# A change to a kernel

A Trainium2 kernel in raw Bass. Each change is traced through the code before it is run; then its result is given, and at the end why.

## The inputs

The reference program's inputs, by name, type and shape:

~~~text
x: float32 [32, 64, 512]
ctx_1024: float32 [32, 64, 128]
mask_SxS2_ff0: float32 [64, 64]
L0_attn_Wq_d: float32 [512, 12]
L0_attn_bq_d: float32 [12]
L0_attn_W_qk: float32 [12, 128]
L0_attn_b_qk: float32 [128]
L0_attn_Wkv_d: float32 [512, 4]
L0_attn_bkv_d: float32 [4]
L0_attn_Wv_u: float32 [4, 512]
L0_attn_bv_u: float32 [512]
L0_attn_Wo: float32 [512, 512]
L0_attn_bo: float32 [512]
L0_ffn_W_up: float32 [512, 512]
L0_ffn_gate_w: float32 [4, 512]
L0_ffn_expert_bias: float32 [4]
L0_ffn_lora_A: float32 [4, 8, 512]
L0_ffn_lora_B: float32 [4, 512, 8]
L1_attn_up_w: float32 [128, 512]
L1_attn_gate_w: float32 [128, 512]
L1_attn_local_point: float32 [128]
L1_attn_local_approx_output: float32 [512, 128]
L1_attn_fuse_weight: float32 [512, 128, 6]
L1_attn_discount_factor: float32 [6]
L1_attn_ffn_gate_w: float32 [1248, 512]
L1_attn_ffn_up_w: float32 [1248, 512]
L1_attn_ffn_down_w: float32 [512, 1248]
L1_xattn_Wq: float32 [64, 64]
L1_xattn_Wk: float32 [64, 64]
L1_xattn_Wv: float32 [64, 64]
L1_xattn_Wskip: float32 [64, 64]
L1_ffn_gate_w: float32 [512, 8]
L1_ffn_up_w: float32 [512, 1024]
L1_ffn_down_w: float32 [1024, 512]
L1_ffn_fc1_w: float32 [512, 256]
L1_ffn_fc2_w: float32 [256, 512]
L1_ffn_expert_w: float32 [256, 256]
L1_ffn_ln_gamma: float32 [512]
L1_ffn_ln_beta: float32 [512]
~~~

## The kernel

This version passes the check below. Parts that the changes do not touch are left out, as marked.

~~~python
import math
from contextlib import ExitStack
import concourse.bass as bass
from concourse import mybir
F32 = mybir.dt.float32
F16 = mybir.dt.float16
BF16 = mybir.dt.bfloat16
ALU = mybir.AluOpType
ACT = mybir.ActivationFunctionType
AX = mybir.AxisListType
NSEQ, S, D = 32, 64, 512
TOK = NSEQ * S
NT = TOK // 128
KB = D // 128
NC = 4
TC = NT // NC
CH = 128 * TC
EPS = 1e-5
H = 32
# ... lines 20 to 24 left out
WS = 2.0 ** 8
# ... lines 26 to 64 left out
def wait_apart(eng, sem, value, marks):
    eng.wait_ge(sem, value)
    eng.sem_inc(marks, 1)
# ... lines 68 to 72 left out
        last = nc.tensor.transpose(ps[:, 128 * k:128 * k + 128], xn[:, 128 * k:128 * k + 128], held.ident[:])
# ... lines 74 to 110 left out
def update_tile(v, nc, held, c, i, ready, x_sum, scale, read, marks, credit=1):
# ... lines 112 to 116 left out
def stats_tile(v, nc, held, c, i, read, read_at, marks):
    apart, stats = marks
# ... lines 119 to 128 left out
def soft_unit(nc, v, sems, bufs, u, slot, credit=0):
    s_ready, top_ready, t_ready, sub_ready = sems
    p_s, top, prob = bufs
    scores = p_s[:, 2 * slot:2 * slot + 2, :].rearrange("p b (h k) -> p (b h) k", k=S)
# ... lines 133 to 142 left out
def transpose_unit(nc, pe, held, sems, p_t, prob, u, slot):
    exp_ready, pt_ready, t_ready = sems
# ... lines 145 to 152 left out
def high_pt(nc, act, sems, pt, p_t, u, slot, credit=0):
    t_ready, v_ready, pt_high = sems
# ... lines 155 to 164 left out
def stage_a(nc, held, a):
    with ExitStack() as es:
        def sb(name, shape, dt=F32):
            return es.enter_context(nc.sbuf_tensor("a_" + name, shape, dt))
        def sem(name):
            held.used_up.append(nc.alloc_semaphore("a_" + name))
            return held.used_up[-1]
        def pb(name, shape):
            return es.enter_context(nc.psum_tensor("a_" + name, shape, F32))
# ... lines 174 to 176 left out
        bd = held.bd
# ... lines 178 to 186 left out
        pt = [sb("pt_high", [128, 3, 2, D], F16), sb("pt_low", [128, 3, 2, D], F16)]
# ... lines 188 to 193 left out
        wv_bd = spare[:, 4 * D:4 * D + 512].rearrange("p (o h d) -> p o h d", o=4, h=H)
        bv_rep = spare[:, 4 * D + 512:4 * D + 1024].rearrange("p (o n) -> p o n", o=4)
        sel_wv = spare[:, 4 * D + 1024:4 * D + 1152].rearrange("p (o h) -> p o h", o=4)
        bvo = spare[0:2, 4 * D + 1536:5 * D + 1536]
# ... lines 198 to 213 left out
        p_st = pb("p_st", [128, 2, D])
        p_v = pb("p_v", [128, D])
        p_m = pb("p_m", [128, D])
        p_f = pb("p_f", [128, 2, D])
        vb_clear, xn_ready, tr_ready, xt_ready, lat_ready, kf_ready, kh_ready, keys_ready, bd_ready, vt_ready, \
# ... lines 219 to 221 left out
            fold_ready, wvo_read, y_high, y_low, growth_ready, growth_exp, delta_ready, par_v, masks_ready, next_clear, kt_in, cd_in, next_high, next_ks, next_low, next_vb, par_a, par_b, par_c = (sem(n) for n in (
# ... lines 223 to 234 left out
        last = {4: ("Y", NC - 1, 0), 6: ("P", NC - 1, 0), 7: ("Y", NC - 1, 1)}
# ... lines 236 to 238 left out
        after = {N: [("P", NC - 1, 1), ("Y", NC - 1, 2)], N + 1: [("P", NC - 1, 2)]}
# ... lines 240 to 254 left out
        held.rs_steps = 4 * NC - 2
# ... lines 256 to 259 left out
        with nc.Block() as block:
            @block.sync
            def _(sp):
# ... lines 263 to 267 left out
                def spread(c):
                    sp.wait_ge(keys_ready, c + 1)
                    sp.wait_ge(bd_clear, 2)
                    if c >= 2:
                        sp.wait_ge(st_ready, 2 * TC * (c - 1))
                    for h in range(2, 8):
                        for r in range(3):
                            p = slice(32 * r + DL * h, 32 * r + DL * h + DL)
                            fetch(bd[p, c % 2, :, h, :], keys[p, :].rearrange("p (b k) -> p b k", k=S), bd_in)
# ... lines 277 to 308 left out
            def _(pool):
# ... lines 310 to 358 left out
                def rstd_next(c):
                    tiles = slice(TC * c, TC * c + TC)
                    pool.wait_ge(stats, TC * (c + 1))
                    nc.gpsimd.tensor_scalar(held.ve[:, tiles], held.mv[:, tiles, 1], EPS, None,
                                            ALU.add).then_inc(held.rs_ready, 1)
                    pool.wait_ge(held.rs_ready, 2 * NC + 2 * c + 1)
                    nc.gpsimd.tensor_tensor(held.rstd[:, tiles, 0], held.ve[:, tiles], held.mhalf[:, tiles],
                                            ALU.pow).then_inc(held.rs_ready, 1)
# ... lines 367 to 422 left out
            def _(v):
                made = 0
# ... lines 425 to 428 left out
                def stats_x(c):
                    v.wait_ge(x_in[c], 16)
                    for i in range(TC):
                        nc.vector.bn_stats(xst[:, i, :], held.X[:, TC * c + i, :]).then_inc(x_stats, 1)
# ... lines 433 to 436 left out
                def norm(c, i):
                    v.wait_ge(held.rs_ready, 2 * c + 2)
                    if TC * c + i >= 2:
                        v.wait_ge(tr_ready, TC * c + i - 1)
                    norm_tile(nc, held, xn[:, i % 2, :], TC * c + i).then_inc(xn_ready, 1)
# ... lines 442 to 451 left out
                def spread(c, heads):
                    v.wait_ge(keys_ready, c + 1)
                    v.wait_ge(bd_clear, 1 + c % 2)
                    if c >= 2:
                        v.wait_ge(st_ready, 2 * TC * (c - 1))
                    for h in heads:
                        nc.vector.tensor_scalar(bd[0:PR, c % 2, :, h, :], keys[0:PR, :].rearrange("p (b k) -> p b k", k=S),
                                                held.mask_a[:, h:h + 1], None, ALU.mult).then_inc(bd_ready, 1)
                def values(c):
                    v.wait_ge(vt_ready, c + 1)
                    v.wait_ge(vb_clear, 4)
                    if c >= 2:
                        v.wait_ge(v_ready, 2 * TC * (c - 1))
# ... lines 465 to 468 left out
                    for h in range(2):
                        r = slice(64 * h, 64 * h + 64)
                        v.wait_ge(vb_high, 2 * c + h + 1)
                        nc.vector.tensor_tensor(vb[1][r, c % 2, :, h, 0:DL], vt[r], vb[0][r, c % 2, :, h, 0:DL],
                                                ALU.subtract).then_inc(vb_ready, 1)
# ... lines 474 to 476 left out
                    nc.vector.scalar_tensor_tensor(qs[r, c % 2, g, :], bank(("Q", c, g))[r], 1.0 / WS,
                                                   qs[r, c % 2, g, :], ALU.mult, ALU.subtract).then_inc(q_low, 1)
                def peak(n):
                    v.wait_ge(s_ready, n + 1)
                    if n >= 2:
                        v.wait_ge(m_ready, n - 1)
                    nc.vector.tensor_reduce(top[:, n % 2, :], p_s[:].rearrange("p b (h k) -> p (b h) k", k=S),
                                            AX.X, ALU.max).then_inc(top_ready, 1)
                def norm_z(t):
                    c, i = t // TC, t % TC
                    sums = p_v[:, 0:2 * UH * (DL + 1)].rearrange("p (s h n) -> p s h n", s=2, n=DL + 1)
                    v.wait_ge(v_ready, 2 * t + 2)
                    nc.vector.reciprocal(rec[:], sums[:, :, :, DL]).then_inc(rec_ready, 1)
                    if c:
                        v.wait_ge(zt_ready, c)
                    v.wait_ge(rec_ready, t + 1)
                    nc.vector.tensor_tensor(z[:, i, :, :, :], sums[:, :, :, 0:DL],
                                            rec[:].rearrange("p s (h a) -> p s h a", a=1)
                                            .broadcast_to([128, 2, UH, DL]), ALU.mult).then_inc(z_ready, 1)
# ... lines 496 to 499 left out
                def update(c, i):
                    t = TC * c + i
                    v.wait_ge(o_ready, t + 1)
                    nc.vector.scalar_tensor_tensor(held.X[:, t, :], bank(("P" if c == NC - 1 else "O", c, i)), 1.0 / (AS * WS),
                                                   held.X[:, t, :], ALU.mult, ALU.add).then_inc(x_read, 1)
                def measure(c, i):
                    t = TC * c + i
                    v.wait_ge(x_read, t + 1)
                    nc.vector.bn_stats(held.st[:, i, :], held.X[:, t, :]).then_inc(bn_ready, 1)
                    v.wait_ge(bn_ready, t + 1)
                    nc.vector.bn_aggr(held.mv[:, t, :], held.st[:, i, :]).then_inc(stats, 1)
# ... lines 511 to 520 left out
                def latent_weights():
# ... lines 522 to 529 left out
                    nc.vector.tensor_scalar(held.kq_bias[:], kq_raw, held.ident[:, 96 + 2 * QL:97 + 2 * QL], AS,
                                            ALU.add, ALU.mult).then_inc(wkq_ready, 1)
                def query_weights():
                    qr = slice(96, 97 + 2 * QL)
                    step(nc.vector.tensor_scalar(wqk_s[qr, :, :], wqk_raw[qr, :, :], WS, None, ALU.mult))
                    v.wait_ge(cast, made)
# ... lines 536 to 541 left out
                    v.wait_ge(cast, made)
# ... lines 543 to 546 left out
                def spread_wv():
                    v.wait_ge(par_v, 32)
                    v.wait_ge(pat, 13)
                    for o in range(4):
                        nc.vector.tensor_tensor(
                            wv_bd[:, o, :, :], wv_t[:, o:o + 1, :].broadcast_to([128, H, DL]),
                            sel_wv[:, o, :].rearrange("p (h a) -> p h a", a=1).broadcast_to([128, H, DL]),
                            ALU.mult).then_inc(wv_ready, 1)
                def spread_bv():
                    for o in range(4):
# ... lines 557 to 572 stand in the diff
                                                   ALU.mult, ALU.subtract).then_inc(wvo_read, 1)
                def make_onehot():
                    v.wait_ge(par_c, 160)
                    v.wait_ge(pat, 17)
                    step(nc.vector.tensor_reduce(held.mask_b[:], sel_b, AX.X, ALU.add))
                    step(nc.vector.tensor_reduce(mask_top, mask4, AX.X, ALU.max))
                    for m in (0, 64):
                        step(nc.vector.tensor_tensor(held.onehot[:, m:m + 64], held.ident[:, 0:64], held.ident[:, 64:128],
                                                     ALU.add))
                    v.wait_ge(cast, made)
                    nc.vector.tensor_scalar(held.mask_bs[:], held.mask_b[:], AS, None, ALU.mult).then_inc(masks_ready, 1)
                    step(nc.vector.tensor_scalar(mask4, mask4, mask_top, DH ** 0.5 * XS * AS, ALU.subtract, ALU.mult))
                def make_masks():
                    v.wait_ge(cast, made)
                    step(nc.vector.tensor_copy(held.mk01[:], mask4))
                    v.wait_ge(cast, made)
                    step(nc.vector.tensor_tensor(mask_rest, mask4, held.mk01[:], ALU.subtract))
                    v.wait_ge(cast, made)
                    step(nc.vector.tensor_copy(held.mk01[64:128, :], mask_rest[64:128, :]))
                    step(nc.vector.tensor_copy(held.mk2[:], mask_rest))
                    v.wait_ge(cast, made)
# ... lines 594 to 619 left out
                        low_y(0)
                def after_peak(c, j):
# ... lines 622 to 630 stand in the diff
                            make_masks()
                        if j == 5:
                            make_rest()
                    if j == (6 if c == 0 else 1) and c + 2 < NC:
                        norm(c + 2, 0)
                        norm(c + 2, 1)
                    if j == 7 and c + 2 < NC:
                        norm(c + 2, 2)
                        norm(c + 2, 3)
# ... lines 640 to 647 left out
                    if more and 3 <= j < 5:
                        spread(c + 1, range(j - 3, j - 2))
# ... lines 650 to 653 left out
                nc.vector.memset(bd[0:96, 0, :, :, :], 0.0).then_inc(bd_clear, 1)
                v.wait_ge(pat, 9)
                step(nc.vector.tensor_reduce(held.mask_a[:], sel_a, AX.X, ALU.add))
                step(nc.vector.tensor_reduce(sel_q, held.ident[:, 96 + QL:96 + 2 * QL], AX.X, ALU.add))
                step(nc.vector.tensor_reduce(held.sel_low[:], held.ident[:, 32:64], AX.X, ALU.add))
                nc.vector.tensor_copy(held.ident16[:], held.ident[:]).then_inc(id_ready, 1)
# ... lines 660 to 665 stand in the diff
                spread_wv()
                for i in range(TC):
                    norm(0, i)
# ... lines 669 to 687 stand in the diff
                    if n + 1 < N:
                        peak(n + 1)
# ... lines 690 to 704 left out
                v.wait_ge(stats, NT)
            @block.scalar
            def _(act):
# ... lines 708 to 722 left out
                def high_query(c, g):
# ... lines 724 to 726 left out
                    nc.scalar.activation(qs[0:PR, c % 2, g, :], bank(("Q", c, g))[0:PR], ACT.Copy,
                                         scale=1.0 / WS).then_inc(q_high, 1)
# ... lines 729 to 759 left out
                def expo(n):
                    act.wait_ge(st_ready, n + 1)
                    if n >= 2:
                        act.wait_ge(pt_ready, n - 1)
                    nc.scalar.activation(ex[:, n % 2, :, :], p_st[:], ACT.Exp,
                                         scale=DL ** -0.5 / (AS * AS)).then_inc(exp_ready, 1)
                def high_p(n):
                    act.wait_ge(exp_ready, n + 1)
                    if n >= 3:
                        act.wait_ge(v_ready, n - 2)
                    nc.scalar.activation(pt[0][:, n % 3, :, :], ex[:, n % 2, :, :], ACT.Copy).then_inc(pt_high, 1)
# ... lines 771 to 775 left out
                def high_weights(q):
                    part = slice(PC * q, PC * q + PC)
                    act.wait_ge(wc_in, 16)
                    nc.scalar.activation(held.wc_hi[:, part], raw[:, q, :], ACT.Copy, scale=WS).then_inc(wc_high, 1)
# ... lines 780 to 822 left out
            def _(pe):
                def claim(use):
# ... lines 825 to 831 left out
                    if kind == "V":
                        pe.wait_ge(vb_ready, 2 * c + 2)
# ... lines 834 to 867 left out
                        last = nc.tensor.matmul(bank(("Q", c, g))[0:PR],
                                                w[0:KQ, g, :, :].rearrange("p a n -> p (a n)"), keys[0:KQ, :],
                                                start=w is held.wqk[0], stop=w is held.wqk[1])
                    last.then_inc(q_ready, 1)
                def turn_z(c):
                    pe.wait_ge(z_ready, TC * c + TC)
# ... lines 874 to 882 left out
                def output(c, i):
                    pe.wait_ge(zt_low, c + 1)
                    pe.wait_ge(wvo_read, 4)
# ... lines 886 to 896 left out
                def turn_y(i):
                    pe.wait_ge(z_ready, TC * (NC - 1) + i + 1)
# ... lines 899 to 903 left out
                                                    held.ident[r, r], start=True, stop=True)
                    last.then_inc(zt_ready, 1)
# ... lines 906 to 912 stand in the diff
                def fold_bvo(os):
                    pe.wait_ge(wv_ready, 8)
                    for o in os:
                        nc.tensor.matmul(p_st[:, 1, :], bv_rep[:, o, :], wo[:, o, :], start=o == 0, stop=False)
                    if 3 in os:
                        nc.tensor.matmul(p_st[:, 1, :], held.ones[0:1, :], bo, start=False, stop=True).then_inc(fold_ready, 1)
                def front(use):
                    kind, c, i = use
                    claim(use)
# ... lines 922 to 937 left out
                def scores(n):
                    c, i, slot = n // 8, n % 8 // 2, n % 2
                    if c:
                        pe.wait_ge(bd_in, 288 * c)
                    pe.wait_ge(bd_ready, 8 + 2 * c)
                    pe.wait_ge(q_low, 4 * c + 2 * slot + 2)
                    if n:
                        pe.wait_ge(top_ready, n)
                    for gi in range(2):
                        for s in range(2):
                            at = 128 * i + 64 * s
                            last = nc.tensor.matmul(p_s[64 * s:64 * s + 64, gi, :],
                                                    qs[0:PR, c % 2, 2 * slot + gi, at:at + 64],
                                                    bd[0:PR, c % 2, 2 * i + s, :, :].rearrange("p h k -> p (h k)"),
                                                    start=True, stop=True)
                    last.then_inc(s_ready, 1)
# ... lines 954 to 961 left out
                def keep_warm(times):
                    for _ in range(times):
                        nc.tensor.matmul(p_m[0:96, :], held.ident16[:, 0:96],
                                         held.ident16[:].rearrange("p (a n) -> p a n", a=1).broadcast_to([128, 4, 128]),
                                         start=True, stop=True)
                def scores_t(n):
                    c, i, slot = n // 8, n % 8 // 2, n % 2
# ... lines 969 to 975 stand in the diff
                        at = 128 * i + 64 * s
                        for hp in range(4):
                            last = nc.tensor.matmul(p_st[:, s, 128 * hp:128 * hp + 128],
                                                    bd[:, c % 2, 2 * i + s, 2 * hp:2 * hp + 2, :]
# ... lines 980 to 982 left out
                    last.then_inc(st_ready, 1)
                def attend(n):
# ... lines 985 to 990 stand in the diff
                        for hp in range(4):
                            at = (DL + 1) * (UH * s + 8 * slot + 2 * hp)
                            last = mm3(nc, p_v[:, at:at + 2 * (DL + 1)],
# ... lines 994 to 996 left out
                    last.then_inc(v_ready, 1)
                pe.wait_ge(id_ready, 1)
                keep_warm(EARLY_WARM)
# ... lines 1000 to 1018 stand in the diff
                    if n == 7:
                        keep_warm(6)
                    if n + 1 < N:
                        scores(n + 1)
                    if n in TAIL:
                        keep_warm(TAIL[n])
                    if n >= 2:
# ... lines 1026 to 1031 stand in the diff
                            keep_warm(3)
                        for use in chunk_uses(n // 8, n % 8):
                            front(use)
                        keep_warm(WAITS.get(n, light(n // 8, n % 8)))
                    else:
                        for use in after[n]:
                            if use == ("P", NC - 1, 2):
                                keep_warm(5)
                            front(use)
# ... lines 1041 to 1048 left out
def part_b(nc, held, a, es):
    p = Part()
    if True:
        def sb(name, shape, dt=F32):
            return es.enter_context(nc.sbuf_tensor("b_" + name, shape, dt))
        def sem(name):
            return held.sems.enter_context(nc.semaphore("b_" + name))
# ... lines 1056 to 1058 left out
        kt, bd, ks, cd, vb = held.b_kt, held.b_bd, held.b_ks, held.b_cd, held.b_vb
        top = sb("top", [128, 2, UH], BF16)
        prob = held.wf_hi[:, 0:8 * D].bitcast(F32).rearrange("p (b h k) -> p b h k", b=2, h=UH)
        pt = [w[:, 8 * D:12 * D].rearrange("p (b q n) -> p b q n", b=2, q=2) for w in (held.wf_hi, held.wf_lo)]
        rec = sb("rec", [128, 2, UH])
        o = held.wf_lo[:, 0:4 * D].bitcast(F32).rearrange("p (b k q h d) -> p b k q h d", b=2, k=KB, q=4, h=2)
        p_s, p_t, p_x, p_v = held.p_up, held.p_y[:, 0:2, :], held.p_y[:, 2, :], held.p_y[:, 3, :]
        vb_ready, xn_ready, tr_ready, hi_ready, xt_ready, bd_high, bd_ready, ks_ready, \
            s_ready, top_ready, sub_ready, exp_ready, t_ready, pt_high, pt_ready, v_ready, rec_ready, \
            z_ready, x_ready, bn_ready, stats, nm_ready = (sem(n) for n in (
                "vb_ready", "xn_ready", "tr_ready", "hi_ready",
                "xt_ready", "bd_high", "bd_ready", "ks_ready", "s_ready", "top_ready", "sub_ready", "exp_ready", "t_ready",
                "pt_high", "pt_ready", "v_ready", "rec_ready", "z_ready", "x_ready", "bn_ready", "stats", "nm_ready"))
        kt_in = [sem(f"kt_in_{b}") for b in range(2)]
        cd_in = [sem(f"cd_in_{b}") for b in range(2)]
        VB = 5
        VW = 8
        ctx_b = a["ctx"].rearrange("(b k) n -> k b n", k=S)
        rs_at = held.rs_steps = held.rs_steps + 2
        held.rs_c = rs_at
        held.rs_steps += 2 * NC
        held.b_done = v_ready, VW + N
        held.b_outputs = z_ready, N
        if True:
            def sync(sp):
                def fetch(c, i):
# ... lines 1085 to 1094 left out
                    sp.wait_ge(vb_ready, VB * t + VB)
# ... lines 1096 to 1103 left out
            def gpsimd(pool):
                late = slice(NT - TC, NT)
                nc.gpsimd.tensor_scalar(held.ve[:, late], held.mv[:, late, 1], EPS, None, ALU.add).then_inc(held.rs_ready, 1)
# ... lines 1107 to 1110 left out
                nc.gpsimd.tensor_tensor(held.nmr[:], held.mv[:, :, 0], held.rstd[:, :, 0], ALU.mult).then_inc(nm_ready, 1)
                pool.wait_ge(nm_ready, 1)
                nc.gpsimd.tensor_scalar(held.nmr[:], held.nmr[:], -1.0, None, ALU.mult).then_inc(nm_ready, 1)
                pool.sem_inc(vb_ready, 3 * VB)
                pool.sem_inc(bd_ready, 5)
                def tile(c, i, fresh):
                    t, b = TC * c + i, i % 2
                    for h in range(2):
                        wait_apart(pool, vb_ready if h == 0 else bd_ready, VB * t + 2 * VB if h == 0 else 2 * t + 4,
                                   held.apart)
                        wait_apart(pool, ks_ready, 2 * t + h + 1, held.apart)
                        wait_apart(pool, bd_high, 2 * t + h + 1, held.apart)
# ... lines 1123 to 1126 left out
                    made = VB * t + 2 * VB
                    if fresh:
                        wait_apart(pool, cd_in[b], 32 * (TC // 2 * c + i // 2), held.apart)
                    wait_apart(pool, bd_ready, 2 * t + 5, held.apart)
                    nc.gpsimd.tensor_scalar(cd[:, b, :, :], cd[:, b, :, :], AS, None, ALU.mult).then_inc(vb_ready, 1)
                    wait_apart(pool, vb_ready, made + 1, held.apart)
                    wait_apart(pool, v_ready, 2 * t + 2, held.apart)
                    halves = [(slice(64 * h, 64 * h + 64), h) for h in range(2)]
                    part = slice(2 * i, 2 * i + 2)
                    for r, h in halves:
                        nc.gpsimd.tensor_copy(vb[0][r, part, :, h, 0:DH],
                                              cd[r, b, :, :].rearrange("p b (g d) -> p b g d", g=G8)
                                              ).then_inc(vb_ready, 1)
                    for r, h in halves:
                        wait_apart(pool, vb_ready, made + 2 + h, held.apart)
# ... lines 1142 to 1147 stand in the diff
                def rstd_next(c):
                    tiles = slice(TC * c, TC * c + TC)
                    pool.wait_ge(stats, TC * c + TC)
                    pool.wait_ge(vb_ready, VB * (min(TC * c + 2 * TC, NT) + 2))
                    rstd_steps(nc, pool, held, tiles, held.rs_c + 2 * c)
                    pool.wait_ge(held.rs_ready, held.rs_c + 2 * c + 2)
                    nc.gpsimd.tensor_tensor(held.nmr[:, tiles], held.mv[:, tiles, 0], held.rstd[:, tiles, 0],
                                            ALU.mult).then_inc(held.nmr_ready, 1)
                    pool.wait_ge(held.nmr_ready, 2 * c + 1)
                    nc.gpsimd.tensor_scalar(held.nmr[:, tiles], held.nmr[:, tiles], -1.0, None,
                                            ALU.mult).then_inc(held.nmr_ready, 1)
                for c in range(1, NC):
                    for i in range(TC):
                        tile(c, i, True)
                    rstd_next(c - 1)
                rstd_next(NC - 1)
            def vector(v):
                def norm(t):
                    norm_tile(nc, held, xn[:, t % 2, :], t).then_inc(xn_ready, 1)
                def low_x(t):
# ... lines 1168 to 1171 left out
                def peak(n):
                    slot = n % 2
                    v.wait_ge(s_ready, n + 1)
                    if n >= 2:
                        v.wait_ge(sub_ready, n - 1)
                    nc.vector.tensor_reduce(top[:, slot, :],
                                            p_s[:, 2 * slot:2 * slot + 2, :].rearrange("p b (h k) -> p (b h) k", k=S),
                                            AX.X, ALU.max, negate=True).then_inc(top_ready, 1)
                def low_p(n):
                    low_pt(nc, v, pt_high, pt_ready, pt, p_t, n, n % 2)
                def norm_o(n):
                    slot, t = n % 2, n // 2
                    sums = p_v[:, 0:2 * KB * VC].rearrange("p (k q n) -> p k q n", k=KB, n=DH + 1)
                    v.wait_ge(v_ready, VW + n + 1)
# ... lines 1186 to 1191 stand in the diff
                        rec[:, slot, :].rearrange("p (k q a) -> p k q a", k=KB, a=1).broadcast_to([128, KB, 4, DH]),
                        ALU.mult).then_inc(z_ready, 1)
                def add(t):
                    v.wait_ge(z_ready, 2 * t + 2)
                    nc.vector.tensor_tensor(held.X[:, t, :], held.X[:, t, :],
                                            o[:, t % 2, :, :, :, :].rearrange("p k q h d -> p (k q h d)"),
                                            ALU.add).then_inc(x_ready, 1)
                def measure(t):
                    v.wait_ge(x_ready, t + 1)
                    nc.vector.bn_stats(held.st[:, t % TC, :], held.X[:, t, :]).then_inc(bn_ready, 1)
                    v.wait_ge(bn_ready, t + 1)
                    nc.vector.bn_aggr(held.mv[:, t, :], held.st[:, t % TC, :]).then_inc(stats, 1)
                norm(0)
                norm(1)
                low_x(0)
                low_x(1)
                for n in range(-2, N + 2):
                    if n >= N - 2:
                        norm_o(n - 2)
                    if 0 <= n < N:
# ... lines 1212 to 1218 stand in the diff
                        p.c.low(v, 1)
                    if n == N - 1:
                        p.c.gate(v, 0)
                    if n + 2 < N:
# ... lines 1223 to 1230 stand in the diff
                    act.wait_ge(nm_ready, 2)
                    act.wait_ge(tr_ready, t - 1)
                    nc.scalar.activation(xn[:, t % 2, :], held.X[:, t, :], ACT.Identity, bias=held.nmr[:, t:t + 1],
                                         scale=held.rstd[:, t, 0:1]).then_inc(xn_ready, 1)
# ... lines 1235 to 1262 left out
                def high_p(n):
                    if n >= 2:
                        act.wait_ge(v_ready, VW + n - 1)
                    for b in range(2):
                        act.wait_ge(t_ready, 2 * n + b + 1)
                        nc.scalar.activation(pt[0][:, n % 2, b, :], p_t[:, b, :], ACT.Copy, scale=PS).then_inc(pt_high, 1)
# ... lines 1269 to 1296 left out
            def tensor(pe):
                pe.sem_inc(v_ready, VW)
# ... lines 1299 to 1303 left out
                def scores(n):
                    slot, t = n % 2, n // 2
                    pe.wait_ge(xt_ready, t + 1)
                    pe.wait_ge(bd_ready, 2 * t + 5)
                    if n >= 2:
                        pe.wait_ge(exp_ready, n - 1)
                    banks = (2 * slot, 2 * slot + 1)
                    for r in banks:
                        nc.tensor.matmul(p_s[:, r, :], held.onehot[:],
                                         held.mk01[:].rearrange("p (a k) -> p a k", a=1).broadcast_to([128, 8, S]),
                                         start=True, stop=False)
                    for q, r in enumerate(banks):
                        half = slice(64 * q, 64 * q + 64)
                        nc.tensor.matmul(p_s[:, r, :], held.onehot[half, :],
                                         held.mk2[half, :].rearrange("p (a k) -> p a k", a=1).broadcast_to([64, 8, S]),
                                         start=False, stop=False)
                    for k in range(KB):
                        for term, (x, w) in enumerate(((xt[0], bd[0]), (xt[0], bd[1]), (xt[1], bd[0]))):
                            for s in range(2):
                                seq = slice(128 * (t % TC) + 64 * s, 128 * (t % TC) + 64 * s + 64)
                                for r in banks:
                                    pair = slice(32 * r, 32 * r + 32)
                                    last = nc.tensor.matmul(p_s[64 * s:64 * s + 64, r, 128 * k:128 * k + 128],
                                                            x[pair, k, seq], w[pair, :, k, seq],
                                                            start=False, stop=k == KB - 1 and term == 2)
                    last.then_inc(s_ready, 1)
# ... lines 1330 to 1338 left out
                def turn_p(n):
                    pe.wait_ge(exp_ready, n + 1)
                    for q in range(2):
                        if n:
                            pe.wait_ge(pt_ready, 2 * n + q - 1)
# ... lines 1344 to 1348 left out
                def attend(n):
                    slot, t = n % 2, n // 2
                    pe.wait_ge(pt_ready, 2 * n + 2)
                    pe.wait_ge(vb_ready, VB * t + 3 * VB)
                    if n:
                        pe.wait_ge(z_ready, n)
# ... lines 1355 to 1363 left out
                def keep_warm(times):
                    for _ in range(times):
                        nc.tensor.matmul(p_v, held.ident16[:],
                                         held.ident16[:].rearrange("p (a n) -> p a n", a=1).broadcast_to([128, 4, 128]),
                                         start=True, stop=True)
# ... lines 1369 to 1393 left out
def part_c(nc, held, a, es):
    def sb(name, shape, dt=F32):
        return es.enter_context(nc.sbuf_tensor("c_" + name, shape, dt))
    def sem(name):
        return held.sems.enter_context(nc.semaphore("c_" + name))
# ... lines 1399 to 1412 left out
    xn_ready, t_ready, hi_ready, xt_ready, aux_ready, gated, zp_ready, zt_ready, zh_ready, zl_ready, zc_ready, ident_ready, lora_hi, \
        lora_lo, out_ready, updated, stats = (sem(n) for n in (
# ... lines 1415 to 1419 left out
    held.rs_d = held.rs_steps - 2 * NC
    p = Part()
    p.stats, p.updated, p.zp_ready, p.xt_ready = stats, updated, zp_ready, xt_ready
# ... lines 1423 to 1463 left out
    def measure(v, t):
        stats_tile(v, nc, held, t // TC, t % TC, updated, t + 1, (held.apart, stats))
# ... lines 1466 to 1490 left out
    def norm(act, t):
        act.wait_ge(held.nmr_ready, 2 * (t // TC) + 2)
        if t >= 2:
            act.wait_ge(t_ready, t - 1)
        nc.scalar.activation(xn[:, t % 2, :], held.X[:, t, :], ACT.Identity, bias=held.nmr[:, t:t + 1],
                             scale=held.rstd[:, t, 0:1]).then_inc(xn_ready, 1)
# ... lines 1497 to 1591 left out
    p.low, p.norm, p.trans, p.high, p.aux, p.main, p.gate = low, norm, trans, high, aux, main, gate
    p.gpsimd, p.vector, p.scalar, p.tensor = gpsimd, vector, scalar, tensor
    return p
def part_d(nc, held, a, es, c_part):
    if True:
        def sb(name, shape, dt=F32):
            return es.enter_context(nc.sbuf_tensor(name, shape, dt))
        def sem(name):
            return held.sems.enter_context(nc.semaphore("d_" + name))
# ... lines 1601 to 1605 left out
        xn_ready, t_ready, hi_ready, xt_ready, up_ready, terms_in, sg_ready, keep_ready, val_ready, \
            hh_ready, h_ready, down_done, y_ready, y_read, stats = (sem(n) for n in (
# ... lines 1608 to 1622 left out
        if True:
# ... lines 1624 to 1667 left out
            def vector(v):
# ... lines 1669 to 1678 left out
                def norm(c, i):
                    if i == 0:
                        v.wait_ge(held.rs_ready, held.rs_e)
                    v.wait_ge(t_ready, TC * c + i + 1)
                    norm_tile(nc, held, xn[:, i % 2, :], TC * c + i).then_inc(xn_ready, 1)
# ... lines 1684 to 1746 left out
                def add(i):
                    t = NT - TC + i
                    v.wait_ge(y_ready, t + 1)
                    nc.vector.scalar_tensor_tensor(held.X[:, t, :], p_y[:, i, :], 1.0 / (HS * WS), held.X[:, t, :],
                                                   ALU.mult, ALU.add).then_inc(y_read, 1)
                def measure(i):
                    stats_tile(v, nc, held, NC - 1, i, y_read, NT - TC + i + 2, (held.apart, stats))
# ... lines 1754 to 1894 left out
def part_e(nc, held, a, es):
    M = 128
    NJ = 2 * KB
    XB = 6
    def sb(name, shape, dt=F32):
        return es.enter_context(nc.sbuf_tensor("e_" + name, shape, dt))
    def sem(name):
        return held.sems.enter_context(nc.semaphore("e_" + name))
# ... lines 1903 to 1931 left out
    held.rs_e = held.rs_steps
# ... lines 1933 to 1977 left out
    def norm(v, t):
        v.wait_ge(held.rs_ready, held.rs_e + 2 * (t // TC) + 2)
        if t >= XB:
            v.wait_ge(o_ready, t - XB + 1)
        norm_tile(nc, held, xn[:, t % XB, :], t).then_inc(xn_ready, 1)
# ... lines 1983 to 2039 left out
    def expo(act, t):
# ... lines 2041 to 2045 left out
        scores = score_banks(t).rearrange("p (j m) -> p j m", j=NJ)
# ... lines 2047 to 2080 left out
    def scores(pe, t):
        pe.wait_ge(xn_ready, t + 1)
        pe.wait_ge(keys_ready, t + 1)
        if t >= 2:
            pe.wait_ge(exp_ready, t - 1)
        for k in range(KB):
            for s, half in enumerate(halves):
                last = nc.tensor.matmul(score_banks(t)[:, D * s + 128 * k:D * s + 128 * k + 128],
                                        xn[half, t % XB, 128 * k:128 * k + 128], keys[half, t % 3, s, :],
                                        start=True, stop=True)
        last.then_inc(s_ready, 1)
# ... lines 2092 to 2130 left out
    e.norm, e.soft, e.total, e.update, e.scores, e.fold_values, e.values, e.output, e.transposes = \
# ... lines 2132 to 2134 left out
def part_f(nc, held, a, out, es, e):
    if True:
        def sb(name, shape, dt=F32):
            return es.enter_context(nc.sbuf_tensor("f_" + name, shape, dt))
        def sem(name):
            return held.sems.enter_context(nc.semaphore("f_" + name))
# ... lines 2141 to 2165 left out
        held.rs_f = held.rs_steps
        held.rs_steps += 2 * NC
        f = Part()
        if True:
# ... lines 2170 to 2224 left out
            def vector(v):
# ... lines 2226 to 2295 left out
                def spread(pair):
                    at = 2 * (NT - TC) + 4 * pair
                    for i in (2 * pair, 2 * pair + 1):
                        v.wait_ge(y_read, NT - TC + i + 2)
                        nc.vector.bn_stats(yst[:, i, :], y[:, i, :]).then_inc(y_steps, 1)
                    for j, i in enumerate((2 * pair, 2 * pair + 1)):
                        v.wait_ge(y_steps, at + j + 1)
                        nc.vector.bn_aggr(ymv[:, i, :], yst[:, i, :]).then_inc(y_steps, 1)
# ... lines 2304 to 2451 left out
def share_buffers(nc, held, es):
    def sb(name, shape, dt=F32):
        return es.enter_context(nc.sbuf_tensor(name, shape, dt))
# ... lines 2455 to 2461 left out
    held.d_xn, held.d_xt, held.d_hid, held.d_sg, held.d_hf, held.d_term = xn, xt, hid, sg, hf, term
def stages_bcdef(nc, held, a, out):
    with ExitStack() as es:
        held.p_up = es.enter_context(nc.psum_tensor("p_up", [128, 4, D], F32))
        held.p_y = es.enter_context(nc.psum_tensor("p_y", [128, TC, D], F32))
        held.nmr = es.enter_context(nc.sbuf_tensor("nmr", [128, NT], F32))
        held.nmr_ready = held.sems.enter_context(nc.semaphore("nmr_ready"))
# ... lines 2469 to 2510 left out
def build(nc, a, out):
    held = Held()
    with ExitStack() as es:
        def sb(name, shape, dt=F32):
            return es.enter_context(nc.sbuf_tensor(name, shape, dt))
        held.sems = es
        held.used_up = []
        held.apart = es.enter_context(nc.semaphore("apart"))
        held.rs_ready = es.enter_context(nc.semaphore("rs_ready"))
        held.rs_steps = 0
        held.X = sb("X", [128, NT, D])
        held.mv = sb("mv", [128, NT, 2])
        held.st = sb("st", [128, TC, 6])
        held.mvc = sb("mvc", [128, TC, 2])
        held.ve = sb("ve", [128, NT])
        held.rstd = sb("rstd", [128, NT, 1])
        held.mhalf = sb("mhalf", [128, NT])
        held.ident = sb("ident", [128, 128])
        held.ones = sb("ones", [128, 128])
        held.onehot = sb("onehot", [128, 128], BF16)
        held.ident16 = sb("ident16", [128, 128], BF16)
        held.mask_a = sb("mask_a", [96, 8])
        held.mask_b = sb("mask_b", [128, 2])
        held.mask_bs = sb("mask_bs", [128, 2])
        held.mk01 = sb("mk01", [128, S], BF16)
        held.mk2 = sb("mk2", [128, S], BF16)
        held.nlp = sb("nlp", [128, 1])
        held.growth = sb("growth", [128, G6])
        held.gam = sb("gam", [128, D])
        held.bet = sb("bet", [128, D])
        held.ebias = sb("ebias", [128, EX4])
        held.rank = sb("rank", [128, EX4])
        held.wd_hi = sb("wd_hi", [128, DW], F16)
        held.wd_lo = sb("wd_lo", [128, DW], F16)
# ... lines 2545 to 2550 left out
        held.b_bd = [views["bd_" + n].rearrange("p (h k t) -> p h k t", h=2, k=KB) for n in ("high", "low")]
        held.b_vb = [views["vb_" + n].rearrange("p (b g h d) -> p b g h d", b=2 * TC, g=G8, h=2) for n in ("high", "low")]
        held.b_kt = views["kt"].bitcast(F32).rearrange("p (b k n) -> p b k n", b=2, k=KB)
        held.b_ks = views["ks"].bitcast(F32)
        held.b_cd = views["cd"].bitcast(F32).rearrange("p (a b n) -> p a b n", a=2, b=2)
        held.wd_raw = sb("wd_raw", [128, 2, PD])
        held.wd_in = [es.enter_context(nc.semaphore(f"wd_in_{b}")) for b in range(2)]
        held.wc_hi, held.wc_lo = (held.wd_hi[:, DW - n * CW:DW - n * CW + CW] for n in (2, 1))
        held.lora_raw = held.wd_hi[:, DW - 2 * CW - 2 * D:DW - 2 * CW].bitcast(F32)
        held.lora = held.wd_hi[:, DW - 2 * CW - 3 * D:DW - 2 * CW - 2 * D]
        if True:
            with ExitStack() as first:
                def sf(name, shape, dt=F32):
                    return first.enter_context(nc.sbuf_tensor(name, shape, dt))
# ... lines 2565 to 2573 left out
        held.wf_hi = sb("wf_hi", [128, FW], F16)
        held.wf_lo = sb("wf_lo", [128, FW], F16)
# ... lines 2576 to 2623 left out
~~~

## The check

Each version is built for the chip and then run in the instruction-level simulator with its race detector on. The run must end, and the outputs must be finite and agree with the reference within bounds. A version can fail by a data race, a semaphore race, a deadlock, NaN or inf, wrong values, a read of memory that it has not written, or a refusal by the build. The simulator fills memory that was never written with NaN and refuses most reads of bytes that still belong to an earlier tile.

## Change 1, to the kernel above

~~~diff
--- before.py
+++ after.py
@@ -557,16 +557,17 @@
                         nc.vector.tensor_scalar(bv_rep[:, o, :], held.ones[:], bv_col[:, o:o + 1], None,
                                                 ALU.mult).then_inc(wv_ready, 1)
                 def split_wvo():
-                    v.wait_ge(fold_ready, 1)
-                    p_wvo = p_st[:, 0, :]
+                    v.wait_ge(fold_ready, 2)
+                    p_wvo = p_v[:]
                     nc.vector.tensor_scalar(held.wvo[0][:], p_wvo, WS, None, ALU.mult).then_inc(wvo_read, 1)
-                    v.wait_ge(wvo_read, 1)
+                    v.wait_ge(wvo_read, 2)
                     nc.vector.scalar_tensor_tensor(held.wvo[1][:], p_wvo, WS, held.wvo[0][:],
                                                    ALU.mult, ALU.subtract).then_inc(wvo_read, 1)
+                def read_bvo():
+                    v.wait_ge(fold_ready, 1)
+                    nc.vector.tensor_scalar(bvo, p_st[0:2, 1, :], WS, None, ALU.mult).then_inc(wvo_read, 1)
                 def split_bvo():
-                    v.wait_ge(fold_ready, 2)
-                    nc.vector.tensor_scalar(bvo, p_st[0:2, 1, :], WS, None, ALU.mult).then_inc(wvo_read, 1)
-                    v.wait_ge(wvo_read, 3)
+                    v.wait_ge(wvo_read, 1)
                     step(nc.vector.tensor_copy(bvo_h, bvo))
                     v.wait_ge(cast, made)
                     nc.vector.scalar_tensor_tensor(held.bvo[:], bvo_h, held.ident[0:2, 1:2], bvo,
@@ -622,9 +623,12 @@
                     more = c + 1 < NC
                     if c == 0:
                         if j == 0:
+                            split_wvo()
+                        if j == 1:
                             stats_x(2)
-                        if j == 1:
+                        if j == 2:
                             make_onehot()
+                            split_bvo()
                         if j == 3:
                             stats_x(3)
                         if j == 4:
@@ -660,6 +664,7 @@
                 v.wait_ge(cast, made)
                 step(nc.vector.tensor_tensor(held.sel_low[:], held.sel_low[:], sel_q, ALU.add))
                 step(nc.vector.tensor_scalar(not_q, sel_q, -1.0, 1.0, ALU.mult, ALU.add))
+                nc.vector.memset(bd[0:96, 1, :, :, :], 0.0).then_inc(bd_clear, 1)
                 v.wait_ge(cast, made)
                 stats_x(0)
                 latent_weights()
@@ -669,19 +674,18 @@
                 spread_bv()
                 query_weights()
                 stats_x(1)
-                nc.vector.memset(bd[0:96, 1, :, :, :], 0.0).then_inc(bd_clear, 1)
                 make_keys(0)
-                spread(0, range(8))
+                spread(0, range(4))
                 values(0)
-                split_wvo()
+                spread(0, range(4, 8))
                 low_query(0, 0)
                 low_query(0, 1)
+                norm(1, 0)
+                norm(1, 1)
+                peak(0)
                 low_query(0, 2)
                 low_query(0, 3)
-                peak(0)
-                split_bvo()
-                norm(1, 0)
-                norm(1, 1)
+                read_bvo()
                 for n in range(N + 2):
                     if n < N:
                         before_peak(n // 8, n % 8)
@@ -906,7 +910,7 @@
                 def fold_wvo(o):
                     pe.wait_ge(par_b, 32)
                     pe.wait_ge(wv_ready, 4)
-                    last = nc.tensor.matmul(p_st[:, 0, :], wv_bd[:, o, :, :].rearrange("p h d -> p (h d)"),
+                    last = nc.tensor.matmul(p_v[:], wv_bd[:, o, :, :].rearrange("p h d -> p (h d)"),
                                             wo[:, o, :], start=o == 0, stop=o == 3)
                     if o == 3:
                         last.then_inc(fold_ready, 1)
@@ -969,7 +973,7 @@
                     pe.wait_ge(mx_ready, n + 1)
                     pe.wait_ge(delta_ready, 1 if c == 0 else 2)
                     if n == 0:
-                        pe.wait_ge(wvo_read, 3)
+                        pe.wait_ge(wvo_read, 1)
                     if n:
                         pe.wait_ge(exp_ready, n)
                     for s in range(2):
@@ -985,6 +989,8 @@
                     c, i, slot = n // 8, n % 8 // 2, n % 2
                     pe.wait_ge(pt_ready, n + 1)
                     pe.wait_ge(vb_ready, 2 * c + 2)
+                    if n == 0:
+                        pe.wait_ge(wvo_read, 3)
                     if slot == 0 and n:
                         pe.wait_ge(z_ready, n // 2)
                     for s in range(2):
@@ -1000,19 +1006,18 @@
                 fold_wvo(0)
                 for use in first:
                     if use[0] == "V":
-                        fold_wvo(3)
                         fold_bvo(range(0, 2))
                     front(use)
                     if use[0] == "T" and use[2] in (1, 3):
                         fold_wvo(1 + use[2] // 2)
                     if use[0] == "L":
                         latents(0, range(2, KB))
+                    if use[0] == "Q" and use[2] < 2:
+                        fold_bvo((2 + use[2],))
                     if use[0] == "Q" and use[2] == 1:
-                        fold_bvo(range(2, 4))
-                scores(0)
-                keep_warm(7)
+                        scores(0)
+                keep_warm(2)
                 turn_top(0)
-                keep_warm(6)
                 for use in second:
                     front(use)
                 for n in range(N + 2):
@@ -1026,6 +1031,8 @@
                         attend(n - 2)
                     if n < N:
                         scores_t(n)
+                        if n == 0:
+                            fold_wvo(3)
                         if n // 8 in (1, 2) and n % 8 in (4, 5):
                             keep_warm(2)
                         if n // 8 == NC - 1 and n % 8 == 3:
@@ -1142,6 +1149,14 @@
                         nc.gpsimd.tensor_tensor(vb[1][r, part, :, h, 0:DH],
                                                 cd[r, b, :, :].rearrange("p b (g d) -> p b g d", g=G8),
                                                 vb[0][r, part, :, h, 0:DH], ALU.subtract).then_inc(vb_ready, 1)
+                    if t >= TC:
+                        add(t - TC, made + VB)
+                def add(t, values_done):
+                    pool.wait_ge(vb_ready, values_done)
+                    wait_apart(pool, z_ready, 2 * t + 2, held.apart)
+                    nc.gpsimd.tensor_tensor(held.X[:, t, :], held.X[:, t, :],
+                                            o[:, t % 2, :, :, :, :].rearrange("p k q h d -> p (k q h d)"),
+                                            ALU.add).then_inc(x_ready, 1)
                 tile(0, 1, False)
                 for i in range(2, TC):
                     tile(0, i, True)
@@ -1186,6 +1201,8 @@
                     nc.vector.reciprocal(rec[:, slot, :].rearrange("p (k q) -> p k q", k=KB),
                                          sums[:, :, :, DH]).then_inc(rec_ready, 1)
                     v.wait_ge(rec_ready, n + 1)
+                    if t >= 2:
+                        v.wait_ge(x_ready, t - 1)
                     nc.vector.tensor_tensor(
                         o[:, t % 2, :, 2 * slot:2 * slot + 2, :, :].rearrange("p k q h d -> p k (q h) d"),
                         sums[:, :, :, 0:DH],
@@ -1212,7 +1229,7 @@
                         low_p(n)
                     if 2 <= n < N - 2:
                         norm_o(n - 2)
-                    if n >= 2 and n % 2:
+                    if n % 2 and n // 2 - 1 >= NT - TC:
                         add(n // 2 - 1)
                     if n == N - 2:
                         p.c.low(v, 0)
@@ -1223,8 +1240,9 @@
                         peak(n + 2)
                     if n >= 0 and n % 2 == 0 and n // 2 + 2 < NT:
                         low_x(n // 2 + 2)
-                    if n >= 4 and n % 2 == 0:
-                        measure(n // 2 - 2)
+                    if n >= 6 and n % 2 == 0:
+                        measure(n // 2 - 3)
+                measure(NT - 2)
                 measure(NT - 1)
             def scalar(act):
                 def norm(t):
~~~

### Trace

1. Diff in order.
- `split_wvo` reads `p_v[:]` instead of `p_st[:, 0, :]`, waits `fold_ready` 2, and its own result is at `wvo_read` 2.
- `read_bvo` is split off: it waits `fold_ready` 1 and reads `p_st[0:2, 1, :]`.
- `after_peak`, c == 0: j 0 is split_wvo, j 1 is stats_x(2), j 2 is make_onehot plus split_bvo.
- The second `bd` memset moves earlier.
- The vector prologue is reordered: spread in halves, the norms and peak(0) before low_query 2 and 3.
- `fold_wvo` writes `p_v`. `scores_t(0)` waits `wvo_read` 1, and `attend(0)` waits 3.
- PE prologue: fold_bvo is spread over Q0 and Q1, scores(0) comes after Q1, and fold_wvo(3) comes after scores_t(0).
- Part b, gpsimd: a new `add(t - TC, made + VB)` after each tile with t >= TC, touching X, `o` and `x_ready`.
- Part b, vector: norm_o waits `x_ready` t - 1 for t >= 2. add runs only for t >= NT - TC. measure runs one tile later.

2. wvo_read and fold_ready counts. PE order: fold_bvo's last matmul ends in the prologue (fold_ready 1), and fold_wvo(3) in the loop (2). Vector order: read_bvo gives wvo_read 1, split_wvo gives 2 and 3, and split_bvo presumably the fourth, through its `.then_inc(wvo_read, 1)`. `output` still waits 4. All increments of each semaphore come from one engine in order, so every threshold names one instruction.

3. Can PE and vector block each other around n = 0? Vector reaches `read_bvo` after peak(0), which needs scores(0): bd_ready 8, q_low 2. Both halves of spread and low_query(0, 0) and (0, 1) stand before peak(0). values(0) needs V. The old fold_bvo(range(0, 2)), which starts the group, stood at V and the continuation after Q1, so V precedes Q1; whether it also precedes Q0 is in a left-out list. low_query(0, 2) and (0, 3) come after peak(0), while Q2 and Q3 need only banks released by the earlier low queries, as far as printed. Then scores(1) needs q_low 4, available before read_bvo. scores_t(0) needs wvo_read 1. fold_wvo(3) follows and raises fold_ready to 2. Vector's split_wvo is at after_peak(0, 0), after peak(1), and scores(1) precedes scores_t(0). No cycle is printed. The producers of mx_ready and delta_ready are left out.

4. PSUM p_v. The group opened by fold_wvo(0) with start=True stays open until o == 3. The PSUM page says another `first_mm` in that bank would clear its bits. Printed keep_warm uses p_m, scores p_s, scores_t p_st; the bank table is left out. attend(0), the first printed attention write, waits wvo_read 3, after both vector reads. The p_st read is closed by `pe.wait_ge(wvo_read, 1)` in scores_t(0).

5. bd memset and norms. bd_clear rises to 2 only on vector; spread(0) needs 1 and sync's spread needs 2. Aliasing of bd slot 1 with early data is not visible. norm(1, 0) waits rs_ready 4 and tr_ready 3; norm(1, 1) waits tr_ready 4. Both need only chunk 0 transposes and stats_x(1), already issued.

6. Part b add on gpsimd: operands X and o are in SBUF, both float32, legal. `add` is defined after `tile` but before the first call. NT = 2048 / 128 = 16, TC = 4, N = 32 (n // 2 = t). Pool add(0) follows tile 4, whose values wait v_ready 10 (VW = 8, so attend(1)). The add waits z_ready 2, from norm_o(1). norm_o(4) (t = 2) waits x_ready 1. In general norm_o of tile t needs add(t-2), behind tile t+2, whose values wait for attend(2t-3). No deadlock. Middle trip t = 8: x_ready 7 requires add(6) after tile 10, values after attend(13); it closes likewise.

7. Who raises x_ready? Pool: adds 0 to 11, increments 1 to 12, the last after tile 15. Vector: `if n % 2 and n // 2 - 1 >= NT - TC: add(n // 2 - 1)`, so add(12) at n = 27, add(13) at 29, add(14) at 31, add(15) at 33. Is add(12)'s increment ordered after pool's add(11)? Vector at n = 27 runs norm_o(25): t = 12, `v.wait_ge(x_ready, t - 1)` = 11, which proves only pool add(10). Then add(12) waits `z_ready` 26, which is vector's own increment from norm_o(25).

8. Could another chain carry pool add(11) before vector add(12)? norm_o(25) needs attend(25), which waits vb_ready 5*12+15 = 75, tile 12's values. The peaks issued so far reach n = 28 (peak(n + 2) at n = 26), needing bd_ready 2*14+5, tile 14. Tile 15's values, let alone the add behind them, are needed first by attend(30). z_ready 24 lets pool add(11) start but says nothing of its end. Nothing printed orders the two increments.

9. Consequence. At n = 28 norm_o(26), t = 13, waits x_ready 12, meant as pool's add(11) having read `o[:, 1]`. Eleven pool increments plus vector's add(12) also make 12. Then norm_o(26) may overwrite o slot 1 while pool still reads it. `measure(11)`, also at n = 28, waits `x_ready, t + 1` = 12 and may read X tile 11 before its add. So a wait can be met by different increments, and the overwrite is a data race only as its consequence.

10. Later waits: norm_o(28) needs 13, with pool 12 and vector 1 at that point, unambiguous. Measures: n = 6 gives 0, n = 32 gives 13, then 14 and 15; all sixteen are covered. rstd_next(2) on pool waits stats 12, from measure(11), not blocked. tile's wait on z_ready through `apart` names vector increments only.

11. Weighing. Part a's counts close; its hidden bank table and aliasing remain small risks. The x_ready handover at tile 12 rests wholly on printed lines: two engines raise one semaphore without order, and waits for 12 at norm_o(26) and measure(11) depend on which came. The unordered increments exist on every schedule. The forecast is a semaphore race, with the data race on `o` or X second.

Verdict before the run: it fails with a semaphore race (chance of passing: 9 in 100).

### Result

The version failed with a data race.

~~~text
RaceCondition: Single-core race (core 0)
WRITE(wf_lo) without proper synchronization with prior op READ(wf_lo) which is Pool instruction #214, but this WRITE is only synchronized with Pool instructions through #207.
Prior Instruction I-4353 :  PL TensorTensor out=[dt.float32@X_set+5632:[[8192, 128], [1, 512]]] in=[dt.float32@X_set+5632:[[8192, 128], [1, 512]], dt.float32@wf_lo_set+512:[[4624, 128], [1, 512]]] op=AluOpType.add  update:S[b_x_ready]++1
Current Instruction I-5109 : DVE TensorTensor wait:S[b_x_ready]>=12 out=[dt.float32@wf_lo_set+512:[[4624, 128], [128, 4], [1, 64]]] in=[dt.float32@p_y_set+1536:[[2048, 128], [17, 16], [1, 16]], dt.float32@b_rec_set:[[32, 128], [1, 16], [0, 16]]] op=AluOpType.mult  update:S[b_z_ready]++1
~~~

## Trying a fix

Step 9 found this: Pool #214 is `add(11)`, `X_set+5632` being 11 * 512, and the DVE write is `norm_o(26)`, whose `b_x_ready>=12` counted `add(12)`. Vector's adds must follow that wait; running them one trip later keeps each pool hand-over at its tested distance.

~~~diff
--- before.py
+++ after.py
@@ -1230,6 +1230,6 @@
                     if 2 <= n < N - 2:
                         norm_o(n - 2)
-                    if n % 2 and n // 2 - 1 >= NT - TC:
-                        add(n // 2 - 1)
+                    if n % 2 == 0 and n // 2 - 2 >= NT - TC:
+                        add(n // 2 - 2)
                     if n == N - 2:
                         p.c.low(v, 0)
@@ -1243,4 +1243,5 @@
                     if n >= 6 and n % 2 == 0:
                         measure(n // 2 - 3)
+                add(NT - 1)
                 measure(NT - 2)
                 measure(NT - 1)
~~~

At n = 28 `norm_o(26)` waits for 12 pool increments before `add(12)` makes the thirteenth. Adds 13 and 14 run at n = 30 and 32, and 15 after the loop. Waits for 13 and 14 at n = 30 and 32 are then met. Waiting for tile 15 at n = 28 matches tile 14 at n = 26, so deadlock is unlikely. A fault in later stages remains the main risk. Chance of passing: 85 in 100.

The patched version passed the check.

The run confirms that the patched version, with the vector adds one trip later, ends without a race in the simulator; it was not run on a chip. The patch cures the fault and keeps Pool's twelve adds, giving up only the earlier place of the vector adds. The cause's "Vector's adds must follow that wait" is too strong: they need only follow `add(11)`'s increment. No hunk was tested alone.

## Why change 1 failed

The deciding rule: where every increment is 1, as on `x_ready`, a wait shows the increments it is meant to count only when each other increment of that semaphore is ordered after that wait or after those increments. The Trainium skill's architecture overview supplies the ground: engines run independently and synchronize only through semaphores.

Before the change the vector engine alone raised `x_ready`. `add(11)` stood at n = 25 and `measure(11)` waited for its count at n = 26, both before `norm_o(26)` in the same stream. A chip can be harmed: `norm_o(26)` could overwrite the slot with tile 13's values while Pool still reads tile 11's.

The trace in hindsight. The forecast kind was wrong, though steps 7 to 9 reached the exact pair. Step 11 ranked the unordered increments first, "with the data race on `o` or X second". The printed code already showed two memory accesses with no ordering chain, which is a data race. Nothing printed gives the detector's precedence between the two kinds.

Step 10's first claim is false: "norm_o(28) needs 13, with pool 12 and vector 1 at that point, unambiguous". In the failing version norm_o(28) runs at n = 30, after vector add(12) at n = 27 and add(13) at n = 29, so 11 Pool increments and 2 vector ones also make 13. attend(28) needs only tile 14's values, `vb_ready` 85, so it does not close this either.

The second access named, measure(11) reading X tile 11 early, is closed in the patched version too: its wait for 12 at n = 28 follows norm_o(26)'s wait, which Pool's twelve increments alone can meet.

To carry over. When part of a counted series of operations moves to another engine but both engines still raise the same semaphore, check for every wait, at the handover and after it, that each increment it does not count is ordered after that wait or after the increments it counts, and name the buffer access that an early pass would leave unordered.
